# A change to a kernel

A Trainium2 kernel in Tile for eight cores. Each change is traced through the code before it is run; then its result is given, and at the end why.

## The inputs

From the reference program:

~~~python
kernel_name = 'mk_recurrent_d1_jaxref_r8_56355d'
~~~

The reference program's inputs, by name, type and shape, before any split over the cores:

~~~text
L0_attn_x: bfloat16 [4, 1024, 256]
L0_attn_w_q: bfloat16 [256, 256]
L0_attn_w_k: bfloat16 [256, 64]
L0_attn_w_v: bfloat16 [256, 64]
L0_attn_w_o: bfloat16 [256, 256]
L0_attn_attn_norm_w: bfloat16 [256]
L0_attn_moe_norm_w: bfloat16 [256]
L0_attn_gate_w: bfloat16 [256, 8]
L0_attn_w1: bfloat16 [8, 256, 128]
L0_attn_w3: bfloat16 [8, 256, 128]
L0_attn_w2: bfloat16 [8, 128, 256]
L0_ffn_gate_w: bfloat16 [704, 256]
L0_ffn_up_w: bfloat16 [704, 256]
L0_ffn_down_w: bfloat16 [256, 704]
L0_ffn_gate_s: bfloat16 [704]
L0_ffn_up_s: bfloat16 [704]
L0_ffn_down_s: bfloat16 [256]
~~~

## The kernel

This version passes the check below.

~~~python
import numpy as np
import concourse.bass as bass
import concourse.tile as tile
from concourse import mybir
from concourse.masks import make_identity
F32 = mybir.dt.float32
BF = mybir.dt.bfloat16
FP = mybir.dt.float16
FR = mybir.dt.float32r
AF = mybir.ActivationFunctionType
ALU = mybir.AluOpType
AX = mybir.AxisListType
ET = mybir.EngineType
EPS = 1e-5
NEG = -30000.0
def input_shard_spec():
    return {}
def _tables():
    half = 8
    inv = 1.0 / (10000.0 ** (np.arange(half, dtype=np.float64) / half))
    part = np.arange(128)
    a, i64 = part % 2, part // 2
    par = np.stack([a, 1 - a])
    posk = 128 * np.arange(8)[None, None, :] + (2 * i64 + par)[:, :, None]
    posq = 256 * np.arange(4)[None, None, :] + 2 * part[None, :, None] + np.arange(2)[:, None, None]
    def cs(pos, scale):
        ang = pos[..., None].astype(np.float32) * inv.astype(np.float32)
        c, s = np.cos(ang.astype(np.float64)) * scale, np.sin(ang.astype(np.float64)) * scale
        cc = np.repeat(c, 2, axis=-1)
        ss = np.stack([-s, s], axis=-1).reshape(cc.shape)
        return cc, ss
    kc, ks = cs(posk, 1.0)
    qc, qs = cs(posq, 0.25)
    mrow = -1.5 * np.sqrt(np.log(1.0 + posq))
    mask = np.where((2 * i64 + par)[:, :, None] > 2 * np.arange(64)[None, None, :] + np.arange(2)[:, None, None], NEG, 0.0)
    tab = np.concatenate([kc.reshape(2, 128, 128), ks.reshape(2, 128, 128), qc.reshape(2, 128, 64), qs.reshape(2, 128, 64), mrow, mask], 2)
    return tab.astype(np.float32)
def kernel(tc, ins, outs):
    nc = tc.nc
    out = outs[0]
    V, S, G, PE = nc.vector, nc.scalar, nc.gpsimd, nc.tensor
    tab_d = nc.inline_tensor(_tables(), name="tabs")
    x = ins["L0_attn_x"]
    with (
        tc.sbuf_pool(name="cst", bufs=1) as cst,
        tc.sbuf_pool(name="wk", bufs=2) as wk,
        tc.psum_pool(name="pss", bufs=2) as pss,
        tc.psum_pool(name="pso", bufs=1) as pso,
        tc.psum_pool(name="psm", bufs=3) as psm,
    ):
        wq = cst.tile([128, 2, 384], BF, name="wq")
        S.dma_start(out=wq[:, :, 256:320], in_=ins["L0_attn_w_k"].rearrange("(c d) n -> d c n", d=128))
        S.dma_start(out=wq[:, :, 320:384], in_=ins["L0_attn_w_v"].rearrange("(c d) n -> d c n", d=128))
        S.dma_start(out=wq[:, :, 0:256], in_=ins["L0_attn_w_q"].rearrange("(c d) n -> d c n", d=128))
        nwT = cst.tile([128, 2, 2], BF, name="nwT")
        S.dma_start(out=nwT[:, 0], in_=ins["L0_attn_attn_norm_w"][:].rearrange("(c d) -> d c", d=128))
        pid = nc.sync.partition_id()
        p_sp = pid % 2
        xb = x[bass.ds(pid // 2, 1), :, :].rearrange("b (j i p) d -> i (b j) p d", i=128, p=2)
        xs = cst.tile([128, 2, 4, 256], BF, name="xs")
        tab = cst.tile([128, 452], F32, name="tab_s")
        for jj in range(2):
            for a in range(2):
                nc.sync.dma_start(out=xs[:, a, 2 * jj:2 * jj + 2], in_=xb[:, 2 * jj:2 * jj + 2, bass.ds(p_sp if a == 0 else 1 - p_sp, 1), :].rearrange("i j a d -> i j (a d)"))
            if jj == 0:
                nc.sync.dma_start(out=tab[:], in_=tab_d[bass.ds(p_sp, 1), :, :].rearrange("a p f -> (a p) f"))
        tabk_c = tab[:, 0:128].rearrange("p (b f) -> p b f", b=8)
        tabk_s = tab[:, 128:256].rearrange("p (b f t) -> p b f t", b=8, t=2)
        maskf = tab[:, 388:452]
        gn = cst.tile([128, 2, 6, 256], BF, name="gn")
        for n, nm in enumerate(("L0_ffn_gate_w", "L0_ffn_up_w")):
            nc.sync.dma_start(out=gn[:, n, 0:5], in_=ins[nm][0:640, :].rearrange("(k p) d -> p k d", p=128))
            nc.sync.dma_start(out=gn[:, n, 5], in_=ins[nm][576:704, :])
        dn = cst.tile([128, 2, 704], BF, name="dn")
        nc.sync.dma_start(out=dn[:], in_=ins["L0_ffn_down_w"].rearrange("(c p) i -> p c i", p=128))
        sc_b = cst.tile([128, 2, 6], BF, name="sc_b")
        dsT = cst.tile([128, 2], BF, name="dsT")
        nc.sync.dma_start(out=dsT[:], in_=ins["L0_ffn_down_s"][:].rearrange("(c d) -> d c", d=128))
        for n, nm in enumerate(("L0_ffn_gate_s", "L0_ffn_up_s")):
            nc.sync.dma_start(out=sc_b[:, n, 0:5], in_=ins[nm][0:640].rearrange("(k p) -> p k", p=128))
            nc.sync.dma_start(out=sc_b[:, n, 5:6], in_=ins[nm][576:704].rearrange("(k p) -> p k", p=128))
        wo = cst.tile([128, 2, 256], BF, name="wo")
        nc.sync.dma_start(out=wo[:], in_=ins["L0_attn_w_o"].rearrange("(c d) n -> d c n", d=128))
        gw = cst.tile([128, 2, 8], BF, name="gw")
        nc.sync.dma_start(out=gw[:], in_=ins["L0_attn_gate_w"].rearrange("(c d) n -> d c n", d=128))
        nc.sync.dma_start(out=nwT[:, 1], in_=ins["L0_attn_moe_norm_w"][:].rearrange("(c d) -> d c", d=128))
        w1 = cst.tile([128, 2, 8, 128], BF, name="w1")
        w3 = cst.tile([128, 2, 8, 128], BF, name="w3")
        w2 = cst.tile([128, 8, 256], BF, name="w2")
        for c in range(2):
            nc.sync.dma_start(out=w1[:, c], in_=ins["L0_attn_w1"][:, c * 128:(c + 1) * 128, :].rearrange("e d i -> d e i"))
            nc.sync.dma_start(out=w3[:, c], in_=ins["L0_attn_w3"][:, c * 128:(c + 1) * 128, :].rearrange("e d i -> d e i"))
        nc.sync.dma_start(out=w2[:], in_=ins["L0_attn_w2"].rearrange("e i d -> i e d"))
        epsb = cst.tile([128, 2], F32, name="epsb")
        V.memset(epsb[:, 0:1], EPS)
        V.memset(epsb[:, 1:2], EPS * EPS)
        dum = cst.tile([128, 2], F32, name="dum")
        S.activation(dum[:, 0:1], epsb[:, 0:1], AF.Sqrt)
        mhalf = cst.tile([128, 1], F32, name="mhalf")
        G.memset(mhalf[:], -0.5)
        identf = cst.tile([128, 128], F32, name="identf")
        make_identity(nc, identf[:])
        identh = cst.tile([128, 128], FP, name="identh")
        V.tensor_copy(identh[:], identf[:])
        ident = cst.tile([128, 128], BF, name="ident")
        V.tensor_copy(ident[:], identf[:])
        Kp = cst.tile([128, 8, 4, 64], FP, name="Kp")
        V.memset(Kp[:, :, :, 48:64].bitcast(mybir.dt.uint16), 0x3C00)
        Qp = cst.tile([128, 4, 16, 64], FP, name="Qp")
        G.memset(Qp[:, :, :, 48:64], 0.0)
        Va = cst.tile([128, 8, 4, 17], FP, name="Va")
        G.memset(Va[:, :, :, 16:17], 1.0)
        wr = cst.tile([128, 2, 384], FR, name="wr")
        S.copy(wr[:, :, 256:384], wq[:, :, 256:384])
        for c in range(2):
            for gp in range(2):
                S.copy(wr[:, c, 128 * gp:128 * gp + 128].rearrange("p (r g f) -> p r g f", r=4, g=2),
                       wq[:, c, 128 * gp:128 * gp + 128].rearrange("p (g r f) -> p r g f", r=4, g=2))
        nwf = cst.tile([128, 2, 2], F32, name="nwf")
        V.tensor_copy(nwf[:, 0], nwT[:, 0])
        xnT = cst.tile([128, 2, 4, 128, 2], FR, name="xnT")
        xoT = cst.tile([128, 2, 4, 128], FP, name="xoT")
        xno = cst.tile([128, 4, 256], FP, name="xno")
        KT = cst.tile([128, 2, 8, 128], FP, name="KT")
        QT = cst.tile([128, 2, 4, 4, 128], FP, name="QT")
        gTu = cst.tile([128, 2, 6, 2, 128], BF, name="gTu")
        dT = cst.tile([128, 6, 2, 128], BF, name="dT")
        gff = cst.tile([128, 4, 256], BF, name="gff")
        hd = cst.tile([128, 6, 512], BF, name="hd")
        mine = [cst.tile([128, 256], BF, name=f"mine{j}") for j in range(4)]
        every = [cst.tile([128, 8, 256], BF, name=f"every{j}") for j in range(4)]
        lnst = {}
        def stats(jj):
            st = cst.tile([128, 4, 6], F32, name=f"st{jj}")
            mv = cst.tile([128, 4, 2], F32, name=f"mv{jj}")
            for a in range(2):
                for u in range(2):
                    V.bn_stats(st[:, 2 * a + u], xs[:, a, 2 * jj + u])
                    V.bn_aggr(mv[:, 2 * a + u], st[:, 2 * a + u])
            sd = cst.tile([128, 6], F32, name=f"sd{jj}")
            S.activation(sd[:, 0:4], mv[:, :, 1], AF.Sqrt, bias=epsb[:, 1:2], scale=1.0 + EPS)
            S.activation(sd[:, 4:6], mv[:, 0:2, 1], AF.Sqrt, bias=epsb[:, 0:1])
            rr = cst.tile([128, 6], F32, name=f"rr{jj}")
            V.reciprocal(rr[:], sd[:])
            lnst[jj] = (mv, rr)
            if jj == 1:
                S.activation(dum[:, 1:2], sd[:, 0:1], AF.Exp)
        def prep(j):
            mv, rr = lnst[j // 2]
            u = j % 2
            xc = wk.tile([128, 2, 256], F32, name="xc")
            for a in range(2):
                (V if a == 0 else G).tensor_scalar(xc[:, a], xs[:, a, j], mv[:, 2 * a + u, 0:1], rr[:, 2 * a + u:2 * a + u + 1], ALU.subtract, ALU.mult)
            for c in range(2):
                pT = psm.tile([128, 2, 128], F32, name="pT", tag="m")
                for a in range(2):
                    PE.transpose(pT[:, a], xc[:, a, c * 128:(c + 1) * 128], identf[:])
                S.activation(xnT[:, c, j].rearrange("p i a -> p a i"), pT[:], AF.Copy, scale=nwf[:, 0, c:c + 1])
            pk = psm.tile([128, 2, 128], F32, name="pk", tag="m")
            for hh in range(2):
                for c in range(2):
                    PE.matmul(pk[:, hh], xnT[:, c, j, 64 * hh:64 * hh + 64].rearrange("p i a -> p (i a)"), wr[:, c, 256:384], start=c == 0, stop=c == 1)
            pq = psm.tile([128, 256], F32, name="pq", tag="m")
            for c in range(2):
                PE.matmul(pq[:], xnT[:, c, j, :, 0], wr[:, c, 0:256], start=c == 0, stop=c == 1)
            b0 = 2 * j
            k1 = wk.tile([128, 2, 4, 16], F32, name="k1")
            k2 = wk.tile([128, 2, 4, 8, 2], F32, name="k2")
            k3 = wk.tile([128, 2, 4, 16], F32, name="k3")
            V.tensor_tensor(k1[:], pk[:, :, 0:64].rearrange("p h (g f) -> p h g f", g=4),
                            tabk_c[:, b0:b0 + 2].unsqueeze(2).to_broadcast([128, 2, 4, 16]), ALU.mult)
            kv = pk[:, :, 0:64].rearrange("p h (g f t) -> p h g f t", g=4, t=2)
            for t in range(2):
                V.tensor_tensor(k2[:, :, :, :, t], kv[:, :, :, :, 1 - t],
                                tabk_s[:, b0:b0 + 2, :, t].unsqueeze(2).to_broadcast([128, 2, 4, 8]), ALU.mult)
            S.copy(Va[:, b0:b0 + 2, :, 0:16], pk[:, :, 64:128].rearrange("p h (g f) -> p h g f", g=4))
            G.tensor_tensor(k3[:], k1[:], k2[:].rearrange("p h g f t -> p h g (f t)"), ALU.add)
            kp = Kp[:, b0:b0 + 2].rearrange("p b g s -> p (b g) s")
            k3v = k3[:].rearrange("p h g f -> p (h g) f")
            G.tensor_copy(kp[:, :, 0:16], k3v)
            G.tensor_copy(kp[:, :, 32:48], k3v)
            G.tensor_tensor(kp[:, :, 16:32], k3v, kp[:, :, 0:16], ALU.subtract)
            pkt = psm.tile([128, 2, 2, 128], FP, name="pkt", tag="m")
            for hh in range(2):
                for gp in range(2):
                    PE.transpose(pkt[:, gp, hh], Kp[:, b0 + hh, 2 * gp:2 * gp + 2].rearrange("p g s -> p (g s)"), identh[:])
            (V.tensor_copy if j > 1 else S.copy)(KT[:, :, b0:b0 + 2, :], pkt[:])
            qc = tab[:, 256 + 16 * j:272 + 16 * j]
            qs = tab[:, 320 + 16 * j:336 + 16 * j].rearrange("p (f t) -> p f t", t=2)
            q1 = wk.tile([128, 16, 16], F32, name="q1")
            q2 = wk.tile([128, 16, 8, 2], F32, name="q2")
            q3 = wk.tile([128, 16, 16], F32, name="q3")
            V.tensor_tensor(q1[:], pq[:].rearrange("p (h f) -> p h f", h=16), qc.unsqueeze(1).to_broadcast([128, 16, 16]), ALU.mult)
            qv = pq[:].rearrange("p (h f t) -> p h f t", h=16, t=2)
            for t in range(2):
                V.tensor_tensor(q2[:, :, :, t], qv[:, :, :, 1 - t], qs[:, :, t].unsqueeze(1).to_broadcast([128, 16, 8]), ALU.mult)
            V.tensor_tensor(q3[:], q1[:], q2[:].rearrange("p h f t -> p h (f t)"), ALU.add)
            qp = Qp[:, j]
            S.copy(qp[:, :, 0:32].rearrange("p h (u f) -> p h u f", u=2), q3[:].unsqueeze(2).to_broadcast([128, 16, 2, 16]))
            l1 = wk.tile([128, 16], F32, name="l1")
            V.tensor_reduce(l1[:], q3[:], axis=AX.X, op=ALU.add, apply_absolute_value=True)
            V.tensor_scalar(qp[:, :, 48], l1[:], tab[:, 384 + j:385 + j], None, ALU.mult)
            V.tensor_tensor(qp[:, :, 32:48], q3[:], qp[:, :, 0:16], ALU.subtract)
            pqt = psm.tile([128, 2, 4, 128], FP, name="pqt", tag="m")
            for gp in range(2):
                for r in range(4):
                    PE.transpose(pqt[:, gp, r], Qp[:, j, 8 * gp + 2 * r:8 * gp + 2 * r + 2].rearrange("p g s -> p (g s)"), identh[:])
            (V.tensor_copy if j > 1 else S.copy)(QT[:, :, j], pqt[:])
        def prep_own(j):
            mv, rr = lnst[j // 2]
            u = j % 2
            G.tensor_scalar(xno[:, j], xs[:, 0, j], mv[:, u, 0:1], rr[:, 4 + u:5 + u], ALU.subtract, ALU.mult)
            pX = psm.tile([128, 2, 128], FP, name="pX", tag="m")
            for c in range(2):
                PE.transpose(pX[:, c], xno[:, j, c * 128:(c + 1) * 128], identh[:])
            S.copy(xoT[:, :, j], pX[:])
        scf = cst.tile([128, 2, 6], F32, name="scf")
        sch = cst.tile([128, 6], F32, name="sch")
        scp = cst.tile([128, 6], F32, name="scp")
        dsf = cst.tile([128, 2], F32, name="dsf")
        def ffn_weights():
            G.tensor_copy(nwf[:, 1], nwT[:, 1])
            G.tensor_copy(scf[:], sc_b[:])
            G.tensor_scalar(sch[:], scf[:, 0], 0.5, 0.0, ALU.mult, ALU.add)
            G.tensor_tensor(scp[:], sch[:], scf[:, 1], ALU.mult)
            G.memset(scp[0:64, 5:6], 0.0)
            G.tensor_scalar(dsf[:], dsT[:], 0.5, 0.0, ALU.mult, ALU.add)
            for c in range(2):
                G.tensor_scalar(dn[:, c], dn[:, c], dsf[:, c:c + 1], 0.0, ALU.mult, ALU.add)
            for n in range(2):
                for k0 in (0, 4):
                    kn = min(4, 6 - k0)
                    pw = psm.tile([128, 4, 2, 128], BF, name="pw", tag="m")
                    for k in range(kn):
                        for c in range(2):
                            PE.transpose(pw[:, k, c], gn[:, n, k0 + k, c * 128:(c + 1) * 128], ident[:])
                    S.copy(gTu[:, n, k0:k0 + kn], pw[:, 0:kn])
            for k0 in (0, 4):
                kn = min(4, 6 - k0)
                pw = psm.tile([128, 4, 2, 128], BF, name="pw", tag="m")
                for k in range(kn):
                    i0 = 128 * (k0 + k) if k0 + k < 5 else 576
                    for c in range(2):
                        PE.transpose(pw[:, k, c], dn[:, c, i0:i0 + 128], ident[:])
                S.copy(dT[:, k0:k0 + kn], pw[:, 0:kn])
        def ffn_hidden(k):
            pg = psm.tile([128, 512], F32, name="pg", tag="m")
            pu = psm.tile([128, 512], F32, name="pu", tag="m")
            for c in range(2):
                PE.matmul(pg[:], gTu[:, 0, k, c], xoT[:, c].rearrange("p j i -> p (j i)"), start=c == 0, stop=c == 1)
            for c in range(2):
                PE.matmul(pu[:], gTu[:, 1, k, c], xoT[:, c].rearrange("p j i -> p (j i)"), start=c == 0, stop=c == 1)
            th = wk.tile([128, 512], BF, name="thf")
            S.activation(th[:], pg[:], AF.Tanh, scale=sch[:, k:k + 1])
            sg = wk.tile([128, 512], BF, name="sg")
            V.scalar_tensor_tensor(sg[:], th[:], 1.0, pg[:], ALU.add, ALU.mult)
            V.scalar_tensor_tensor(hd[:, k, :], pu[:], scp[:, k:k + 1], sg[:], ALU.mult, ALU.mult)
        def ffn_out(j):
            py = psm.tile([128, 256], F32, name="py", tag="m")
            for k in range(6):
                PE.matmul(py[:], hd[:, k, j * 128:(j + 1) * 128], dT[:, k].rearrange("p c i -> p (c i)"), start=k == 0, stop=k == 5)
            th = wk.tile([128, 256], BF, name="thg")
            S.activation(th[:], py[:], AF.Tanh)
            V.scalar_tensor_tensor(gff[:, j], th[:], 1.0, py[:], ALU.add, ALU.mult)
        Os = {}
        def attn(j):
            O = pso.tile([128, 16, 17], F32, name="O")
            nb = 2 * j + 2
            first = True
            for b in range(nb):
                last = b == nb - 1
                lo = 64 if last else 0
                w = 128 - lo
                for gp in range(2):
                    sp = pss.tile([128, 2, 512], F32, name="sp")
                    diag = b >= 2 * j
                    for gg in range(2):
                        PE.matmul(sp[:, gg, 0:4 * w], KT[64 * gg:64 * gg + 49, gp, b, :], QT[64 * gg:64 * gg + 49, gp, j, :, lo:128], start=True, stop=not diag)
                    if diag:
                        for gg in range(2):
                            PE.matmul(sp[:, gg, 0:4 * w].rearrange("p (r q) -> p r q", r=4)[:, :, 0:64], ident[:],
                                      maskb[:].unsqueeze(1).to_broadcast([128, 4, 64]), start=False, stop=True)
                    pt = wk.tile([128, 2, 512], BF, name="pt", bufs=4)
                    S.activation(pt[:, :, 0:4 * w], sp[:, :, 0:4 * w], AF.Exp)
                    for gg in range(2):
                        g = 2 * gp + gg
                        for r in range(4):
                            PE.matmul(O[lo:128, 4 * g + r, :], pt[:, gg, r * w:(r + 1) * w], Va[:, b, g, :],
                                      start=first, stop=last, skip_group_check=True)
                            first = False
            rz = wk.tile([128, 16], F32, name="rz")
            V.reciprocal(rz[:], O[:, :, 16])
            ao = wk.tile([128, 16, 16], FP, name="ao")
            V.tensor_tensor(ao[:], O[:, :, 0:16], rz[:].unsqueeze(2).to_broadcast([128, 16, 16]), ALU.mult)
            Os[j] = ao
        def post(j, tail=False):
            ao = Os[j]
            pat = psm.tile([128, 2, 128], FP, name="pat", tag="m")
            for c in range(2):
                PE.transpose(pat[:, c], ao[:].rearrange("p h f -> p (h f)")[:, c * 128:(c + 1) * 128], identh[:])
            aoT = wk.tile([128, 2, 128], FP, name="aoT")
            V.tensor_copy(aoT[:], pat[:])
            po = psm.tile([128, 256], F32, name="po", tag="m")
            for c in range(2):
                PE.matmul(po[:], aoT[:, c], wo[:, c], start=c == 0, stop=c == 1)
            s1 = wk.tile([128, 256], F32, name="s1")
            V.tensor_tensor(s1[:], po[:], xno[:, j], ALU.add)
            sq = wk.tile([128, 256], BF, name="sq")
            ss = wk.tile([128, 1], F32, name="ss")
            S.activation(sq[:], s1[:], AF.Square, accum_out=ss[:])
            ms = wk.tile([128, 1], F32, name="ms")
            G.tensor_scalar(ms[:], ss[:], 1.0 / 256, EPS, ALU.mult, ALU.add)
            rstd = wk.tile([128, 1], F32, name="rstd")
            G.tensor_tensor(rstd[:], ms[:], mhalf[:], ALU.pow)
            hm = wk.tile([128, 256], FP, name="hm")
            (V if tail else G).tensor_scalar(hm[:], s1[:], rstd[:], None, ALU.mult)
            pht = psm.tile([128, 2, 128], FP, name="pht", tag="m")
            for c in range(2):
                PE.transpose(pht[:, c], hm[:, c * 128:(c + 1) * 128], identh[:])
            hmT = wk.tile([128, 2, 128], FP, name="hmT")
            for c in range(2):
                V.tensor_scalar(hmT[:, c], pht[:, c], nwf[:, 1, c:c + 1], None, ALU.mult)
            pl = psm.tile([128, 8], F32, name="pl", tag="m")
            for c in range(2):
                PE.matmul(pl[:], hmT[:, c], gw[:, c], start=c == 0, stop=c == 1)
            lg = wk.tile([128, 8], F32, name="lg")
            V.tensor_copy(lg[:], pl[:])
            mx = wk.tile([128, 8], F32, name="mx")
            V.max(mx[:], lg[:])
            nb_ = wk.tile([128, 1], F32, name="nb_")
            V.tensor_scalar(nb_[:], mx[:, 0:1], mx[:, 1:2], -0.5, ALU.add, ALU.mult)
            th = wk.tile([128, 8], F32, name="th")
            S.activation(th[:], lg[:], AF.Tanh, bias=nb_[:])
            ge = wk.tile([128, 8], F32, name="ge")
            V.tensor_scalar(ge[:], lg[:], mx[:, 1:2], 0.25, ALU.is_ge, ALU.mult)
            cw = wk.tile([128, 8], BF, name="cw")
            V.scalar_tensor_tensor(cw[:], th[:], 1.0, ge[:], ALU.add, ALU.mult)
            hT = wk.tile([128, 8, 128], BF, name="hT")
            for hh in range(2):
                pg = psm.tile([128, 4, 128], F32, name="pg2", tag="m")
                pu = psm.tile([128, 4, 128], F32, name="pu2", tag="m")
                for e4 in range(4):
                    e = hh * 4 + e4
                    for c in range(2):
                        PE.matmul(pg[:, e4], w1[:, c, e], hmT[:, c], start=c == 0, stop=c == 1)
                for e4 in range(4):
                    e = hh * 4 + e4
                    for c in range(2):
                        PE.matmul(pu[:, e4], w3[:, c, e], hmT[:, c], start=c == 0, stop=c == 1)
                pc = psm.tile([128, 4, 128], F32, name="pc2", tag="m")
                for e4 in range(4):
                    e = hh * 4 + e4
                    PE.matmul(pc[:, e4], cw[:, e:e + 1].to_broadcast([128, 128]), ident[:], start=True, stop=True)
                sg = wk.tile([128, 4, 128], BF, name="sg2")
                th2 = wk.tile([128, 4, 128], BF, name="th2")
                S.activation(th2[:], pg[:], AF.Tanh, scale=0.5)
                V.scalar_tensor_tensor(sg[:], th2[:], 1.0, pg[:], ALU.add, ALU.mult)
                su = wk.tile([128, 4, 128], BF, name="su2")
                V.tensor_tensor(su[:], pu[:], sg[:], ALU.mult)
                V.tensor_tensor(hT[:, hh * 4:hh * 4 + 4], pc[:], su[:], ALU.mult)
            py = psm.tile([128, 256], F32, name="py2", tag="m")
            for e in range(8):
                PE.matmul(py[:], hT[:, e], w2[:, e], start=e == 0, stop=e == 7)
            s2 = wk.tile([128, 256], F32, name="s2")
            V.tensor_tensor(s2[:], py[:], s1[:], ALU.add)
            s3 = wk.tile([128, 256], F32, name="s3")
            E = V if tail else G
            E.tensor_tensor(s3[:], s2[:], gff[:, j], ALU.mult)
            E.tensor_tensor(mine[j][:], s3[:], xs[:, 0, j], ALU.add)
        def send(j):
            with tc.collective(replica_groups=[list(range(8))], shared_outs=[every[j][:]], sems=1) as cc:
                (recv,) = cc.sems
                inc = cc.remote_dma_broadcast_einops(every[j][:], mine[j][:], remote_sem=recv, repeat="R p f -> S p R f")
                cc.wait_inc(recv, inc, acquire=[every[j][:]])
            for b in range(4):
                nc.sync.dma_start(out=out[b, 256 * j:256 * j + 256, :].rearrange("(i p) d -> i p d", p=2), in_=every[j][:, 2 * b:2 * b + 2])
        maskb = cst.tile([128, 64], BF, name="maskb")
        stats(0)
        G.tensor_copy(maskb[:], maskf)
        prep(0)
        prep(1)
        stats(1)
        attn(0)
        prep(2)
        ffn_weights()
        attn(1)
        prep(3)
        for j in range(4):
            prep_own(j)
        attn(2)
        for k in range(6):
            ffn_hidden(k)
        for j in range(4):
            ffn_out(j)
        post(0)
        post(1)
        attn(3)
        send(0)
        send(1)
        post(2)
        send(2)
        post(3, tail=True)
        send(3)
~~~

## The check

Each version is built for the chip and then run in the instruction-level simulator with its race detector on. The run must end, and the outputs must be finite and agree with the reference within bounds. A version can fail by a data race, a semaphore race, a deadlock, NaN or inf, wrong values, a read of memory that it has not written, or a refusal by the build. The simulator fills memory that was never written with NaN and refuses most reads of bytes that still belong to an earlier tile. Tile gives a tile its slot at its first write; tiles of one tag take their slots in the order in which the code first writes them, while other ready work may be reordered; a deadlock over slots is found when the kernel is built.

## Change 1, to the kernel above

~~~diff
--- before.py
+++ after.py
@@ -62,20 +62,21 @@
         for jj in range(2):
             for a in range(2):
                 nc.sync.dma_start(out=xs[:, a, 2 * jj:2 * jj + 2], in_=xb[:, 2 * jj:2 * jj + 2, bass.ds(p_sp if a == 0 else 1 - p_sp, 1), :].rearrange("i j a d -> i j (a d)"))
-            if jj == 0:
-                nc.sync.dma_start(out=tab[:], in_=tab_d[bass.ds(p_sp, 1), :, :].rearrange("a p f -> (a p) f"))
+        nc.sync.dma_start(out=tab[:], in_=tab_d[bass.ds(p_sp, 1), :, :].rearrange("a p f -> (a p) f"))
         tabk_c = tab[:, 0:128].rearrange("p (b f) -> p b f", b=8)
         tabk_s = tab[:, 128:256].rearrange("p (b f t) -> p b f t", b=8, t=2)
         maskf = tab[:, 388:452]
-        gn = cst.tile([128, 2, 6, 256], BF, name="gn")
+        gT = cst.tile([128, 2, 2, 704], BF, name="gT")
+        dT = cst.tile([128, 6, 256], BF, name="dT")
         for n, nm in enumerate(("L0_ffn_gate_w", "L0_ffn_up_w")):
-            nc.sync.dma_start(out=gn[:, n, 0:5], in_=ins[nm][0:640, :].rearrange("(k p) d -> p k d", p=128))
-            nc.sync.dma_start(out=gn[:, n, 5], in_=ins[nm][576:704, :])
-        dn = cst.tile([128, 2, 704], BF, name="dn")
-        nc.sync.dma_start(out=dn[:], in_=ins["L0_ffn_down_w"].rearrange("(c p) i -> p c i", p=128))
+            for c in range(2):
+                nc.sync.dma_start_transpose(gT[:, n, c, :], ins[nm][:, c * 128:(c + 1) * 128])
+        for k in range(6):
+            i0 = min(128 * k, 576)
+            nc.sync.dma_start_transpose(dT[:, k, :], ins["L0_ffn_down_w"][:, i0:i0 + 128])
         sc_b = cst.tile([128, 2, 6], BF, name="sc_b")
-        dsT = cst.tile([128, 2], BF, name="dsT")
-        nc.sync.dma_start(out=dsT[:], in_=ins["L0_ffn_down_s"][:].rearrange("(c d) -> d c", d=128))
+        dsB = cst.tile([128, 256], BF, name="dsB")
+        nc.sync.dma_start(out=dsB[:], in_=ins["L0_ffn_down_s"][:].partition_broadcast(128))
         for n, nm in enumerate(("L0_ffn_gate_s", "L0_ffn_up_s")):
             nc.sync.dma_start(out=sc_b[:, n, 0:5], in_=ins[nm][0:640].rearrange("(k p) -> p k", p=128))
             nc.sync.dma_start(out=sc_b[:, n, 5:6], in_=ins[nm][576:704].rearrange("(k p) -> p k", p=128))
@@ -123,8 +124,6 @@
         xno = cst.tile([128, 4, 256], FP, name="xno")
         KT = cst.tile([128, 2, 8, 128], FP, name="KT")
         QT = cst.tile([128, 2, 4, 4, 128], FP, name="QT")
-        gTu = cst.tile([128, 2, 6, 2, 128], BF, name="gTu")
-        dT = cst.tile([128, 6, 2, 128], BF, name="dT")
         gff = cst.tile([128, 4, 256], BF, name="gff")
         hd = cst.tile([128, 6, 512], BF, name="hd")
         mine = [cst.tile([128, 256], BF, name=f"mine{j}") for j in range(4)]
@@ -142,20 +141,26 @@
             S.activation(sd[:, 4:6], mv[:, 0:2, 1], AF.Sqrt, bias=epsb[:, 0:1])
             rr = cst.tile([128, 6], F32, name=f"rr{jj}")
             V.reciprocal(rr[:], sd[:])
-            lnst[jj] = (mv, rr)
+            nb = cst.tile([128, 2], F32, name=f"nb{jj}")
+            V.tensor_tensor(nb[:], mv[:, 0:2, 0], rr[:, 4:6], ALU.mult)
+            V.tensor_scalar(nb[:], nb[:], -1.0, None, ALU.mult)
+            lnst[jj] = (mv, rr, nb)
             if jj == 1:
                 S.activation(dum[:, 1:2], sd[:, 0:1], AF.Exp)
         def prep(j):
-            mv, rr = lnst[j // 2]
+            mv, rr, nb = lnst[j // 2]
             u = j % 2
             xc = wk.tile([128, 2, 256], F32, name="xc")
             for a in range(2):
-                (V if a == 0 else G).tensor_scalar(xc[:, a], xs[:, a, j], mv[:, 2 * a + u, 0:1], rr[:, 2 * a + u:2 * a + u + 1], ALU.subtract, ALU.mult)
+                V.tensor_scalar(xc[:, a], xs[:, a, j], mv[:, 2 * a + u, 0:1], rr[:, 2 * a + u:2 * a + u + 1], ALU.subtract, ALU.mult)
             for c in range(2):
                 pT = psm.tile([128, 2, 128], F32, name="pT", tag="m")
                 for a in range(2):
                     PE.transpose(pT[:, a], xc[:, a, c * 128:(c + 1) * 128], identf[:])
-                S.activation(xnT[:, c, j].rearrange("p i a -> p a i"), pT[:], AF.Copy, scale=nwf[:, 0, c:c + 1])
+                if j == 0:
+                    V.tensor_scalar(xnT[:, c, j].rearrange("p i a -> p a i"), pT[:], nwf[:, 0, c:c + 1], None, ALU.mult)
+                else:
+                    S.activation(xnT[:, c, j].rearrange("p i a -> p a i"), pT[:], AF.Copy, scale=nwf[:, 0, c:c + 1])
             pk = psm.tile([128, 2, 128], F32, name="pk", tag="m")
             for hh in range(2):
                 for c in range(2):
@@ -174,17 +179,18 @@
                 V.tensor_tensor(k2[:, :, :, :, t], kv[:, :, :, :, 1 - t],
                                 tabk_s[:, b0:b0 + 2, :, t].unsqueeze(2).to_broadcast([128, 2, 4, 8]), ALU.mult)
             S.copy(Va[:, b0:b0 + 2, :, 0:16], pk[:, :, 64:128].rearrange("p h (g f) -> p h g f", g=4))
-            G.tensor_tensor(k3[:], k1[:], k2[:].rearrange("p h g f t -> p h g (f t)"), ALU.add)
+            E = V if j == 0 else G
+            E.tensor_tensor(k3[:], k1[:], k2[:].rearrange("p h g f t -> p h g (f t)"), ALU.add)
             kp = Kp[:, b0:b0 + 2].rearrange("p b g s -> p (b g) s")
             k3v = k3[:].rearrange("p h g f -> p (h g) f")
-            G.tensor_copy(kp[:, :, 0:16], k3v)
-            G.tensor_copy(kp[:, :, 32:48], k3v)
-            G.tensor_tensor(kp[:, :, 16:32], k3v, kp[:, :, 0:16], ALU.subtract)
+            E.tensor_copy(kp[:, :, 0:16], k3v)
+            E.tensor_copy(kp[:, :, 32:48], k3v)
+            E.tensor_tensor(kp[:, :, 16:32], k3v, kp[:, :, 0:16], ALU.subtract)
             pkt = psm.tile([128, 2, 2, 128], FP, name="pkt", tag="m")
             for hh in range(2):
                 for gp in range(2):
                     PE.transpose(pkt[:, gp, hh], Kp[:, b0 + hh, 2 * gp:2 * gp + 2].rearrange("p g s -> p (g s)"), identh[:])
-            (V.tensor_copy if j > 1 else S.copy)(KT[:, :, b0:b0 + 2, :], pkt[:])
+            V.tensor_copy(KT[:, :, b0:b0 + 2, :], pkt[:])
             qc = tab[:, 256 + 16 * j:272 + 16 * j]
             qs = tab[:, 320 + 16 * j:336 + 16 * j].rearrange("p (f t) -> p f t", t=2)
             q1 = wk.tile([128, 16, 16], F32, name="q1")
@@ -196,7 +202,7 @@
                 V.tensor_tensor(q2[:, :, :, t], qv[:, :, :, 1 - t], qs[:, :, t].unsqueeze(1).to_broadcast([128, 16, 8]), ALU.mult)
             V.tensor_tensor(q3[:], q1[:], q2[:].rearrange("p h f t -> p h (f t)"), ALU.add)
             qp = Qp[:, j]
-            S.copy(qp[:, :, 0:32].rearrange("p h (u f) -> p h u f", u=2), q3[:].unsqueeze(2).to_broadcast([128, 16, 2, 16]))
+            (S.copy if j == 0 else G.tensor_copy)(qp[:, :, 0:32].rearrange("p h (u f) -> p h u f", u=2), q3[:].unsqueeze(2).to_broadcast([128, 16, 2, 16]))
             l1 = wk.tile([128, 16], F32, name="l1")
             V.tensor_reduce(l1[:], q3[:], axis=AX.X, op=ALU.add, apply_absolute_value=True)
             V.tensor_scalar(qp[:, :, 48], l1[:], tab[:, 384 + j:385 + j], None, ALU.mult)
@@ -205,11 +211,11 @@
             for gp in range(2):
                 for r in range(4):
                     PE.transpose(pqt[:, gp, r], Qp[:, j, 8 * gp + 2 * r:8 * gp + 2 * r + 2].rearrange("p g s -> p (g s)"), identh[:])
-            (V.tensor_copy if j > 1 else S.copy)(QT[:, :, j], pqt[:])
+            V.tensor_copy(QT[:, :, j], pqt[:])
         def prep_own(j):
-            mv, rr = lnst[j // 2]
+            mv, rr, nb = lnst[j // 2]
             u = j % 2
-            G.tensor_scalar(xno[:, j], xs[:, 0, j], mv[:, u, 0:1], rr[:, 4 + u:5 + u], ALU.subtract, ALU.mult)
+            S.activation(xno[:, j], xs[:, 0, j], AF.Identity, bias=nb[:, u:u + 1], scale=rr[:, 4 + u:5 + u])
             pX = psm.tile([128, 2, 128], FP, name="pX", tag="m")
             for c in range(2):
                 PE.transpose(pX[:, c], xno[:, j, c * 128:(c + 1) * 128], identh[:])
@@ -217,39 +223,23 @@
         scf = cst.tile([128, 2, 6], F32, name="scf")
         sch = cst.tile([128, 6], F32, name="sch")
         scp = cst.tile([128, 6], F32, name="scp")
-        dsf = cst.tile([128, 2], F32, name="dsf")
         def ffn_weights():
             G.tensor_copy(nwf[:, 1], nwT[:, 1])
             G.tensor_copy(scf[:], sc_b[:])
             G.tensor_scalar(sch[:], scf[:, 0], 0.5, 0.0, ALU.mult, ALU.add)
             G.tensor_tensor(scp[:], sch[:], scf[:, 1], ALU.mult)
             G.memset(scp[0:64, 5:6], 0.0)
-            G.tensor_scalar(dsf[:], dsT[:], 0.5, 0.0, ALU.mult, ALU.add)
-            for c in range(2):
-                G.tensor_scalar(dn[:, c], dn[:, c], dsf[:, c:c + 1], 0.0, ALU.mult, ALU.add)
-            for n in range(2):
-                for k0 in (0, 4):
-                    kn = min(4, 6 - k0)
-                    pw = psm.tile([128, 4, 2, 128], BF, name="pw", tag="m")
-                    for k in range(kn):
-                        for c in range(2):
-                            PE.transpose(pw[:, k, c], gn[:, n, k0 + k, c * 128:(c + 1) * 128], ident[:])
-                    S.copy(gTu[:, n, k0:k0 + kn], pw[:, 0:kn])
-            for k0 in (0, 4):
-                kn = min(4, 6 - k0)
-                pw = psm.tile([128, 4, 2, 128], BF, name="pw", tag="m")
-                for k in range(kn):
-                    i0 = 128 * (k0 + k) if k0 + k < 5 else 576
-                    for c in range(2):
-                        PE.transpose(pw[:, k, c], dn[:, c, i0:i0 + 128], ident[:])
-                S.copy(dT[:, k0:k0 + kn], pw[:, 0:kn])
+            G.tensor_scalar(dsB[:], dsB[:], 0.5, 0.0, ALU.mult, ALU.add)
+            for k in range(6):
+                G.tensor_tensor(dT[:, k], dT[:, k], dsB[:], ALU.mult)
         def ffn_hidden(k):
+            i0 = min(128 * k, 576)
             pg = psm.tile([128, 512], F32, name="pg", tag="m")
             pu = psm.tile([128, 512], F32, name="pu", tag="m")
             for c in range(2):
-                PE.matmul(pg[:], gTu[:, 0, k, c], xoT[:, c].rearrange("p j i -> p (j i)"), start=c == 0, stop=c == 1)
-            for c in range(2):
-                PE.matmul(pu[:], gTu[:, 1, k, c], xoT[:, c].rearrange("p j i -> p (j i)"), start=c == 0, stop=c == 1)
+                PE.matmul(pg[:], gT[:, 0, c, i0:i0 + 128], xoT[:, c].rearrange("p j i -> p (j i)"), start=c == 0, stop=c == 1)
+            for c in range(2):
+                PE.matmul(pu[:], gT[:, 1, c, i0:i0 + 128], xoT[:, c].rearrange("p j i -> p (j i)"), start=c == 0, stop=c == 1)
             th = wk.tile([128, 512], BF, name="thf")
             S.activation(th[:], pg[:], AF.Tanh, scale=sch[:, k:k + 1])
             sg = wk.tile([128, 512], BF, name="sg")
@@ -258,7 +248,7 @@
         def ffn_out(j):
             py = psm.tile([128, 256], F32, name="py", tag="m")
             for k in range(6):
-                PE.matmul(py[:], hd[:, k, j * 128:(j + 1) * 128], dT[:, k].rearrange("p c i -> p (c i)"), start=k == 0, stop=k == 5)
+                PE.matmul(py[:], hd[:, k, j * 128:(j + 1) * 128], dT[:, k], start=k == 0, stop=k == 5)
             th = wk.tile([128, 256], BF, name="thg")
             S.activation(th[:], py[:], AF.Tanh)
             V.scalar_tensor_tensor(gff[:, j], th[:], 1.0, py[:], ALU.add, ALU.mult)
@@ -308,12 +298,10 @@
             sq = wk.tile([128, 256], BF, name="sq")
             ss = wk.tile([128, 1], F32, name="ss")
             S.activation(sq[:], s1[:], AF.Square, accum_out=ss[:])
-            ms = wk.tile([128, 1], F32, name="ms")
-            G.tensor_scalar(ms[:], ss[:], 1.0 / 256, EPS, ALU.mult, ALU.add)
             rstd = wk.tile([128, 1], F32, name="rstd")
-            G.tensor_tensor(rstd[:], ms[:], mhalf[:], ALU.pow)
+            G.tensor_scalar(rstd[:], ss[:], 256 * EPS, -0.5, ALU.add, ALU.pow)
             hm = wk.tile([128, 256], FP, name="hm")
-            (V if tail else G).tensor_scalar(hm[:], s1[:], rstd[:], None, ALU.mult)
+            V.tensor_scalar(hm[:], s1[:], rstd[:], 16.0, ALU.mult, ALU.mult)
             pht = psm.tile([128, 2, 128], FP, name="pht", tag="m")
             for c in range(2):
                 PE.transpose(pht[:, c], hm[:, c * 128:(c + 1) * 128], identh[:])
@@ -347,14 +335,14 @@
                     e = hh * 4 + e4
                     for c in range(2):
                         PE.matmul(pu[:, e4], w3[:, c, e], hmT[:, c], start=c == 0, stop=c == 1)
+                sg = wk.tile([128, 4, 128], BF, name="sg2")
+                th2 = wk.tile([128, 4, 128], BF, name="th2")
+                S.activation(th2[:], pg[:], AF.Tanh, scale=0.5)
+                V.scalar_tensor_tensor(sg[:], th2[:], 1.0, pg[:], ALU.add, ALU.mult)
                 pc = psm.tile([128, 4, 128], F32, name="pc2", tag="m")
                 for e4 in range(4):
                     e = hh * 4 + e4
                     PE.matmul(pc[:, e4], cw[:, e:e + 1].to_broadcast([128, 128]), ident[:], start=True, stop=True)
-                sg = wk.tile([128, 4, 128], BF, name="sg2")
-                th2 = wk.tile([128, 4, 128], BF, name="th2")
-                S.activation(th2[:], pg[:], AF.Tanh, scale=0.5)
-                V.scalar_tensor_tensor(sg[:], th2[:], 1.0, pg[:], ALU.add, ALU.mult)
                 su = wk.tile([128, 4, 128], BF, name="su2")
                 V.tensor_tensor(su[:], pu[:], sg[:], ALU.mult)
                 V.tensor_tensor(hT[:, hh * 4:hh * 4 + 4], pc[:], su[:], ALU.mult)
@@ -364,14 +352,12 @@
             s2 = wk.tile([128, 256], F32, name="s2")
             V.tensor_tensor(s2[:], py[:], s1[:], ALU.add)
             s3 = wk.tile([128, 256], F32, name="s3")
-            E = V if tail else G
+            E = V
             E.tensor_tensor(s3[:], s2[:], gff[:, j], ALU.mult)
             E.tensor_tensor(mine[j][:], s3[:], xs[:, 0, j], ALU.add)
         def send(j):
-            with tc.collective(replica_groups=[list(range(8))], shared_outs=[every[j][:]], sems=1) as cc:
-                (recv,) = cc.sems
-                inc = cc.remote_dma_broadcast_einops(every[j][:], mine[j][:], remote_sem=recv, repeat="R p f -> S p R f")
-                cc.wait_inc(recv, inc, acquire=[every[j][:]])
+            inc = cc.remote_dma_broadcast_einops(every[j][:], mine[j][:], remote_sem=cc.sems[j], repeat="R p f -> S p R f")
+            cc.wait_inc(cc.sems[j], inc, acquire=[every[j][:]])
             for b in range(4):
                 nc.sync.dma_start(out=out[b, 256 * j:256 * j + 256, :].rearrange("(i p) d -> i p d", p=2), in_=every[j][:, 2 * b:2 * b + 2])
         maskb = cst.tile([128, 64], BF, name="maskb")
@@ -395,9 +381,10 @@
         post(0)
         post(1)
         attn(3)
-        send(0)
-        send(1)
-        post(2)
-        send(2)
-        post(3, tail=True)
-        send(3)
+        with tc.collective(replica_groups=[list(range(8))], shared_outs=[e[:] for e in every], sems=4) as cc:
+            send(0)
+            send(1)
+            post(2)
+            send(2)
+            post(3, tail=True)
+            send(3)
~~~

### Trace

1. The diff, in its order.
- `tab` load: moved after all four `xs` loads.
- `gn`, `dn`: replaced by `gT` [128,2,2,704] and `dT` [128,6,256], filled by ten `dma_start_transpose` on sync.
- `dsT`: replaced by `dsB` [128,256], a partition broadcast.
- `gTu` and the old `dT` removed.
- `stats`: adds tile `nb{jj}` [128,2].
- `prep`: both `xc` halves on vector; for j=0 the `xnT` evacuation and K chain move to vector; `KT`, `QT` always vector; the `qp` copy is on gpsimd for j>0.
- `prep_own`: `xno` by a scalar-engine Identity.
- `ffn_weights`: PE transposes dropped, `dT` scaled in place by `dsB`.
- `ffn_hidden`, `ffn_out`: new operand slices.
- `post`: `rstd` in one instruction, 16.0 in `hm`, `pc` after `sg`, final products on vector.
- `send`: one collective with four semaphores over all `every`.

2. Who fills `tab` before its readers? The load writes all 452 columns and is still traced before `G.tensor_copy(maskb[:], maskf)` and `prep(0)`. Only the delay grows; Tile derives the wait from the same tile.

3. Are the transposes legal? The Trainium skill's DMA page asks for an HWDGE issuer, an SBUF destination, 2-byte data, a partition dimension that is a multiple of 16 and 32-byte alignment. Issuer is sync. The other weights are loaded into BF tiles through non-casting DMAs, so the data is bf16. For gate/up the source is [704,128]: 704 = 44·16, result [128,704]. Destination offsets are multiples of 704·2 = 1408 = 44·32 bytes. For down the source is [256,128], result [128,256], offsets 512k bytes. All ten are on one issuing engine; Tile serializes transposes across streams. The shapes close.

4. Do the indices still mean the same weights? `gT[p,n,c,i]` = w[i, 128c+p]. In `ffn_hidden`, `i0 = min(128 * k, 576)` gives 0 for k=0, 384 for k=3, 512 for k=4, 576 for k=5; the last slice is 576:704, within bounds. It is the lhsT with K = d chunk c and M = i, against `xoT[:, c]`, the same chunk. Old `gn[:, n, 5]` also held rows 576:704. `dT[p,k,d]` = down[d, i0+p], 256 output columns, matching the old flattened `(c i)`. Rows 576:640 occur in both k=4 and k=5; `G.memset(scp[0:64, 5:6], 0.0)` remains and zeroes `hd` there for k=5. No double count.

5. Is the down scale applied on the right axis? Formerly `dn[:, c]` had d on partitions, scaled by 0.5·s[d]. Now d is the free axis of `dT[:, k]`, and `dsB` has s[d] along its free axis on every partition. Halving in bf16 is exact barring underflow. `dsB` is written by its DMA before `G.tensor_scalar(dsB[:], ...)`, and `dT` by its transposes before `G.tensor_tensor`; operands are SBUF, so gpsimd may read them. `ffn_out` reads afterwards. The repeat is in a source, which the DMA page allows.

6. `nb`: `mv[:, 0:2, 0]` is the mean for a=0, u=0..1, and `rr[:, 4:6]` is 1/sqrt(var+EPS) for the same two. nb = -mean·r, so Identity with scale r and bias nb gives (x-mean)·r, the old formula. For j=3: `lnst[1]`, u=1, columns `nb[:,1:2]` and `rr[:,5:6]`. Both are [128,1] pointers, which an ACTIVATE accepts. Does the name collide with `nb = 2 * j + 2`? That is local to `attn`, and `nb_` is a different tile name. Tiles in `cst` keep distinct names for jj 0 and 1.

7. `prep` engine moves. For j=0, vector reads `pT` from PSUM, one tensor input, and writes `xnT` in SBUF with a 4-byte dtype; `nwf[:, 0]` was written earlier by vector. `E` for j=0 is vector over `k1`, `k2`, `Kp`, all SBUF. The gpsimd `qp` copy reads `q3` (SBUF) and writes `Qp` columns 0:32; `V.tensor_tensor(qp[:, :, 32:48], ...)` then reads 0:16 on another engine, and Tile inserts that wait. Column 48 is a disjoint write. No gpsimd instruction gained a PSUM operand; `pq`, `pk`, `pkt`, `pqt` are still read by vector or scalar.

8. `rstd` = (ss + 256·EPS)^-0.5; times 16 gives 16/sqrt(256(ss/256+EPS)) = 1/sqrt(ss/256+EPS). Equal to before. The base is positive, so pow gives no NaN. pow ran on gpsimd in tensor form; here it is the second op of a tensor_scalar with an immediate. The Trainium skill does not say whether that form is refused, so a small risk is left. `mhalf` becomes unread but is written.

9. Slots of tag "m" (three). In `post` the first writes per half remain pg2, pu2, pc2; moving `pc` below `sg` changes no order in the tag. pg2 is freed by `sg`, pu2 by `su`, pc2 by `hT`; py2 comes after. In `ffn_weights` six `pw` tiles leave the sequence, which only shortens it. `ao` has two slots: ao(2) waits for `post(0)` to read ao(0); does `post(0)` now depend on attn(2)? Its inputs are ao(0), `xno`, `gff(0)` through `xoT` and `dT`, none made by attn(2)'s normalisation. No cycle.

10. Space: out go 6144 (`gn`) + 2816 (`dn`) + 6144 (`gTu`) bytes per partition; in come 5632 (`gT`) + 512 (`dsB`). PSUM is 2·2+1+3 = 8 banks, unchanged.

11. The collective. `send` reads `cc` from the enclosing `kernel`, bound by `with ... as cc` before the first call. Send j uses `cc.sems[j]` alone: one broadcast increments it, one `wait_inc(cc.sems[j], inc, ...)` meets it, so early arrivals of send 1 cannot satisfy send 0. `acquire=[every[j][:]]` precedes the out DMAs that read it. `every` has no earlier reader, so readiness for all four can be declared at entry. `mine[2]` and `mine[3]` are written by `post(2)` and `post(3)` before their sends, on every core in the same order; neither post needs a received buffer. Can a wait block a producer for ever? A wait for j needs only all cores' send j, whose producers come earlier in the code. This leads to no circular wait.

12. Transposes against remote writes: the skill's hang page warns of crossbar transposes in flight with remote writes. Transposes are issued at the start, and `mine[0]` depends on `gff`, hence on all of `gT` and `dT`; so a core's own send data follows all its own transposes. A peer's write could come only after readiness; whether the ready signal waits for local transposes is not printed.

13. Forecast: no fault found in index, scale, slot or semaphore. The riskiest new accesses are the transposed weights, closed by `i0 = min(128 * k, 576)` together with the `scp` memset, and the shared collective, closed by one semaphore per send. Remaining doubt is a build refusal of the pow form or the transposes, or the collective spanning compute. A pass is expected.

Verdict before the run: it passes the check (chance of passing: 77 in 100).

### Result

The version was refused by the build.

~~~text
AssertionError: tensor_scalar on nc.gpsimd: op0=add and op1=pow must each be one of bypass, add, subtract, mult, max, min, is_equal, is_gt, is_ge, is_le, is_lt, the Pool engine's TENSOR_SCALAR op set (neuron-cc: NCC_IXCG966 "Instruction engine check failed (Pool)"; a bit-vector op pair is a Vector-engine-only form there, NCC_IBIR766). not_equal and the bit-vector ops run on nc.vector.tensor_scalar; divide, pow, mod and abs_max on neither engine's tensor_scalar
~~~

## Trying a fix

The message refuses a `tensor_scalar` on `nc.gpsimd` whose pair is `op0=add`, `op1=pow`: the Pool op set it prints lacks `pow`, and it adds that `pow` is in neither engine's `tensor_scalar`. One printed line has that pair: `G.tensor_scalar(rstd[:], ss[:], 256 * EPS, -0.5, ALU.add, ALU.pow)` in `post`. Step 8 left this form as a small risk. The kernel before the change took its power with `G.tensor_tensor` against `mhalf`, which the build accepted. A repair can supply the base `ss + 256*EPS` through permitted ops, and must take its power -0.5 outside `tensor_scalar`. Moving the line to vector would not help. Multiplying by 1.0, adding `256 * EPS`, then raising to `mhalf` keeps the 16.0 in `hm`. The other gpsimd `tensor_scalar` lines use only mult and add.

~~~diff
--- before.py
+++ after.py
@@ -299,6 +299,8 @@
             ss = wk.tile([128, 1], F32, name="ss")
             S.activation(sq[:], s1[:], AF.Square, accum_out=ss[:])
+            ms = wk.tile([128, 1], F32, name="ms")
+            G.tensor_scalar(ms[:], ss[:], 1.0, 256 * EPS, ALU.mult, ALU.add)
             rstd = wk.tile([128, 1], F32, name="rstd")
-            G.tensor_scalar(rstd[:], ss[:], 256 * EPS, -0.5, ALU.add, ALU.pow)
+            G.tensor_tensor(rstd[:], ms[:], mhalf[:], ALU.pow)
             hm = wk.tile([128, 256], FP, name="hm")
             V.tensor_scalar(hm[:], s1[:], rstd[:], 16.0, ALU.mult, ALU.mult)
~~~

Both patched instructions use forms that the build accepted before, and the 16.0 in `hm` still gives 1/sqrt(ss/256+EPS). The tile `ms` returns with two small slots, and its one reader, the pow right behind its write, depends on no later `ms`, so it adds no cycle over slots. What may still show is a fault that the refusal hid, since the build stopped in `post`: the collective that spans `post(2)` and `post(3)`, or the transposed weights at run time. The transposes were already traced without refusal. A pass is likelier than not. Chance of passing: 76 in 100.

The patched version passed the check.

The run confirms that the build accepts the split form and that the outputs agree with the reference in the simulator; the patched version was not run on a chip. The patch cures the fault for the check, since pow has left `tensor_scalar`. It gives up only the one-instruction `rstd`, and the 16.0 in `hm` stays. The mult and add that write `ms` could also stand on vector, with the pow left where it is.

## Why change 1 failed

The deciding rule is the message's own: gpsimd's `tensor_scalar` has its own op set, and an instruction there with an op outside it is refused as it is built, before values, slots or semaphores come into play. What protected these lines before the change was the split: the scale and the EPS went through a `tensor_scalar` with permitted ops, and the power was a separate two-tensor instruction fed by a constant tile.

On a chip. The build refuses this version, so no program exists and nothing reaches a chip.

The trace in hindsight. Step 8 went wrong. It checked the algebra, noticed that pow "ran on gpsimd in tensor form; here it is the second op of a tensor_scalar with an immediate", and left it as "a small risk". Step 13 named "a build refusal of the pow form" as a doubt and still forecast a pass. The forecast leaned on an op accepted in `tensor_tensor` on gpsimd being accepted in its `tensor_scalar` too. The removed lines hinted otherwise: the passing kernel kept a separate `ms` and a constant tile `mhalf` filled with -0.5 only to feed pow through `tensor_tensor`, a roundabout form when an immediate would do. The op list itself is not printed before the message.

The other doubts of step 13, the transposes and the collective that spans compute, did not come true: the patched version keeps both and passes. The conclusions of steps 3, 4, 9 and 11 on the transposes, the slices at 576, the slots and the semaphores agree with that run.

To carry over. When a change folds two instructions into one `tensor_scalar`, check each op against the set that engine accepts for that instruction; pow accepted in gpsimd's `tensor_tensor` does not carry over to `tensor_scalar`.
